# Rescheduling of the last two groups' dispatch scatters, the "early results landed" signalling, and the split of the final combine between engines

A Trainium2 kernel in raw Bass, reviewed for correctness before it was run.

## The reference

~~~python
import numpy as np
import jax
import jax.numpy as jnp
def _softmax(x, axis=-1):
    return jax.nn.softmax(x, axis=axis)
def _gelu(x):
    return jax.nn.gelu(x, approximate=True)
def _silu(x):
    return jax.nn.silu(x)
def _sigmoid(x):
    return jax.nn.sigmoid(x)
def _layernorm(x, axis=-1, eps=1e-05):
    m = jnp.mean(x, axis=axis, keepdims=True)
    v = jnp.var(x, axis=axis, keepdims=True)
    return (x - m) / jnp.sqrt(v + eps)
def _scatter_add(tgt, idx, src, axis=0):
    return tgt.at[idx].add(src)
def _segment_sum(src, seg, n):
    return jax.ops.segment_sum(src, seg, n)
kernel_name = 'mk_flamingo_gated_d1_seqx_r8_3669c9'
def setup_inputs(seed: int=0):
    np.random.seed(seed)
    _w = jnp.asarray
    def _rec_inputs():
        import jax
        import jax.numpy as jnp
        _rk = jax.random.key(seed)
        x = 7.22e-05 + 1 * jax.random.normal(jax.random.fold_in(_rk, 1), (32, 128, 128), jnp.float32)
        _lenS = 128 - jax.random.randint(jax.random.fold_in(_rk, 7), (32,), 0, max(1, 128 // 4) + 1, jnp.int32)
        _lenS2 = 120 - jax.random.randint(jax.random.fold_in(_rk, 8), (32,), 0, max(1, 120 // 4) + 1, jnp.int32)
        _ctx_1024P = jax.random.normal(jax.random.fold_in(_rk, 11), (32, 16, 128), jnp.float32)
        _ctx_1024c = jax.random.dirichlet(jax.random.fold_in(_rk, 511), 0.3 * jnp.ones((16,), jnp.float32), (32, 120))
        _ctx_1024t = jnp.einsum('bsk,bkd->bsd', _ctx_1024c, _ctx_1024P)
        _ctx_1024t = _ctx_1024t * jax.lax.rsqrt(jnp.mean(jnp.square(_ctx_1024t)) + 1e-12) * 0.953939
        ctx_1024 = 4.13588e-05 + 0.999923 * (_ctx_1024t + 0.3 * jax.random.normal(jax.random.fold_in(_rk, 611), (32, 120, 128), jnp.float32))
        _validS = jnp.arange(128)[None, :] < _lenS[:, None]
        _validS2 = jnp.arange(120)[None, :] < _lenS2[:, None]
        _causal = jnp.tril(jnp.ones((128, 128), dtype=bool))
        mask_SxS2_ik0 = jnp.where(jnp.broadcast_to(_validS2[0:1, :], (128, 120)), 0, 1).astype(jnp.int32)
        _g = jax.random.normal(jax.random.fold_in(_rk, 9001), (2, 1), jnp.float32)
        _g = jnp.sign(_g) * jnp.maximum(jnp.abs(_g), 1.0) + (_g == 0) * 1.0
        g_xattn = _g[0]
        g_ffn = _g[1]
        return (x, ctx_1024, mask_SxS2_ik0, g_xattn, g_ffn)
    x, ctx_1024, mask_SxS2_ik0, g_xattn, g_ffn = _rec_inputs()
    def _L0_xattn_setup():
        import jax, jax.numpy as jnp
        import numpy as np
        D_MODEL = 128
        N_HEADS = 16
        D_K = D_MODEL // N_HEADS
        B, L = (4, 256)
        key = jax.random.key(seed)
        ks = jax.random.split(key, 12)
        s_in = 1.0 / np.sqrt(D_MODEL)
        inp = {'Q': jax.random.normal(ks[0], (B, L, D_MODEL), jnp.float32), 'K': jax.random.normal(ks[1], (B, L, D_MODEL), jnp.float32), 'V': jax.random.normal(ks[2], (B, L, D_MODEL), jnp.float32), 'attn_mask': jnp.tril(jnp.ones((L, L), jnp.int32)), 'Wq': jax.random.normal(ks[3], (D_MODEL, D_MODEL), jnp.float32) * s_in, 'bq': jnp.zeros((D_MODEL,), jnp.float32), 'Wk': jax.random.normal(ks[4], (D_MODEL, D_MODEL), jnp.float32) * s_in, 'bk': jnp.zeros((D_MODEL,), jnp.float32), 'Wv': jax.random.normal(ks[5], (D_MODEL, D_MODEL), jnp.float32) * s_in, 'bv': jnp.zeros((D_MODEL,), jnp.float32), 'Wo': jax.random.normal(ks[6], (D_MODEL, D_MODEL), jnp.float32) * s_in, 'bo': jnp.zeros((D_MODEL,), jnp.float32)}
        return inp
    _L0_xattn_all = _L0_xattn_setup()
    _L0_xattn_in = {k: v for k, v in _L0_xattn_all.items() if k in ('Wq', 'bq', 'Wk', 'bk', 'Wv', 'bv', 'Wo', 'bo')}
    del _L0_xattn_all
    def _L0_ffn_setup():
        import jax, jax.numpy as jnp
        import numpy as np
        D_MODEL = 128
        D_FF = 512
        N_EXPERTS = 8
        TOP_K = 2
        S, B = (256, 4)
        key = jax.random.key(seed)
        ks = jax.random.split(key, 7)
        sc_in = 1.0 / np.sqrt(D_MODEL)
        sc_ff = 1.0 / np.sqrt(D_FF)
        return {'x': jax.random.normal(ks[0], (S, B, D_MODEL), dtype=jnp.float32), 'gate_w': jax.random.uniform(ks[1], (D_MODEL, N_EXPERTS), jnp.float32, -sc_in, sc_in), 'gate_b': jnp.zeros((N_EXPERTS,), jnp.float32), 'w1': jax.random.uniform(ks[2], (N_EXPERTS, D_MODEL, D_FF), jnp.float32, -sc_in, sc_in), 'b1': jax.random.uniform(ks[3], (N_EXPERTS, D_FF), jnp.float32, -sc_in, sc_in), 'w2': jax.random.uniform(ks[4], (N_EXPERTS, D_FF, D_MODEL), jnp.float32, -sc_ff, sc_ff), 'b2': jax.random.uniform(ks[5], (N_EXPERTS, D_MODEL), jnp.float32, -sc_ff, sc_ff)}
    _L0_ffn_all = _L0_ffn_setup()
    _L0_ffn_in = {k: v for k, v in _L0_ffn_all.items() if k in ('gate_w', 'gate_b', 'w1', 'b1', 'w2', 'b2')}
    del _L0_ffn_all
    return {'x': x, 'ctx_1024': ctx_1024, 'mask_SxS2_ik0': mask_SxS2_ik0, 'g_xattn': g_xattn, 'g_ffn': g_ffn, 'L0_xattn_Wq': _L0_xattn_in['Wq'], 'L0_xattn_bq': _L0_xattn_in['bq'], 'L0_xattn_Wk': _L0_xattn_in['Wk'], 'L0_xattn_bk': _L0_xattn_in['bk'], 'L0_xattn_Wv': _L0_xattn_in['Wv'], 'L0_xattn_bv': _L0_xattn_in['bv'], 'L0_xattn_Wo': _L0_xattn_in['Wo'], 'L0_xattn_bo': _L0_xattn_in['bo'], 'L0_ffn_gate_w': _L0_ffn_in['gate_w'], 'L0_ffn_gate_b': _L0_ffn_in['gate_b'], 'L0_ffn_w1': _L0_ffn_in['w1'], 'L0_ffn_b1': _L0_ffn_in['b1'], 'L0_ffn_w2': _L0_ffn_in['w2'], 'L0_ffn_b2': _L0_ffn_in['b2']}
def reference(x, ctx_1024, mask_SxS2_ik0, g_xattn, g_ffn, L0_xattn_Wq, L0_xattn_bq, L0_xattn_Wk, L0_xattn_bk, L0_xattn_Wv, L0_xattn_bv, L0_xattn_Wo, L0_xattn_bo, L0_ffn_gate_w, L0_ffn_gate_b, L0_ffn_w1, L0_ffn_b1, L0_ffn_w2, L0_ffn_b2):
    import jax
    import jax.numpy as jnp
    def _L0_xattn_ref(Q, K, V, Wq, bq, Wk, bk, Wv, bv, Wo, bo, attn_mask):
        import jax, jax.numpy as jnp
        import numpy as np
        D_MODEL = 128
        N_HEADS = 16
        D_K = D_MODEL // N_HEADS
        B, L = (4, 256)
        Bq, Lq, D = Q.shape
        Lk = K.shape[1]
        q = (Q @ Wq.T + bq).reshape(Bq, Lq, N_HEADS, D_K).transpose(0, 2, 1, 3)
        k = (K @ Wk.T + bk).reshape(Bq, Lk, N_HEADS, D_K).transpose(0, 2, 1, 3)
        v = (V @ Wv.T + bv).reshape(Bq, Lk, N_HEADS, D_K).transpose(0, 2, 1, 3)
        scores = jnp.einsum('bhqd,bhkd->bhqk', q, k) / jnp.sqrt(jnp.float32(D_K))
        mask = attn_mask[None, None, :, :]
        scores = jnp.where(mask == 0, jnp.float32(-jnp.inf), scores)
        attn = jax.nn.softmax(scores, axis=-1)
        out = jnp.einsum('bhqk,bhkd->bhqd', attn, v)
        out = out.transpose(0, 2, 1, 3).reshape(Bq, Lq, D)
        return out @ Wo.T + bo
    def _L0_ffn_ref(x, gate_w, gate_b, w1, b1, w2, b2):
        import jax, jax.numpy as jnp
        import numpy as np
        D_MODEL = 128
        D_FF = 512
        N_EXPERTS = 8
        TOP_K = 2
        S, B = (256, 4)
        s, b, d = x.shape
        T = s * b
        x_flat = x.reshape(T, d)
        scores = x_flat @ gate_w + gate_b
        topk_vals, topk_idx = jax.lax.top_k(scores, TOP_K)
        topk_probs = jax.nn.softmax(topk_vals, axis=-1)
        tok = jnp.arange(T)[:, None]
        combine_w = jnp.zeros((T, N_EXPERTS), x.dtype).at[tok, topk_idx].add(topk_probs)
        h = jax.nn.relu(jnp.einsum('td,edf->etf', x_flat, w1) + b1[:, None, :])
        y = jnp.einsum('etf,efd->etd', h, w2) + b2[:, None, :]
        out = jnp.einsum('te,etd->td', combine_w, y)
        return out.reshape(s, b, d)
    x = x + jnp.tanh(g_xattn[0]) * _L0_xattn_ref(_layernorm(x, axis=-1), ctx_1024, ctx_1024, L0_xattn_Wq, L0_xattn_bq, L0_xattn_Wk, L0_xattn_bk, L0_xattn_Wv, L0_xattn_bv, L0_xattn_Wo, L0_xattn_bo, mask_SxS2_ik0)
    x = x + jnp.tanh(g_ffn[0]) * _L0_ffn_ref(_layernorm(x, axis=-1), L0_ffn_gate_w, L0_ffn_gate_b, L0_ffn_w1, L0_ffn_b1, L0_ffn_w2, L0_ffn_b2)
    return x
_drawn_inputs = setup_inputs
def setup_inputs(seed=0):
    import zlib
    import numpy as np
    out = dict(_drawn_inputs(seed))
    spreads = {'L0_xattn_bq': (0.0, 0.279),
     'L0_xattn_bk': (0.0, 0.8),
     'L0_xattn_bv': (0.0, 0.1),
     'L0_xattn_bo': (0.0, 0.1),
     'L0_ffn_gate_b': (0.0, 0.1)}
    factors = {'L0_ffn_b1': 4.807, 'L0_ffn_b2': 3.967}
    for name, (base, spread) in spreads.items():
        noise = np.random.default_rng([zlib.crc32(name.encode()), seed]).standard_normal(out[name].shape)
        drawn = base * np.exp(spread * noise) if base else spread * noise
        out[name] = jnp.asarray(drawn.astype(out[name].dtype))
    for name, factor in factors.items():
        out[name] = (out[name] * factor).astype(out[name].dtype)
    return out
~~~

## The kernel before

This version passed the check below.

Parts that the change does not touch are left out, as marked.

~~~python
from contextlib import ExitStack
import concourse.bass as bass
from concourse import mybir
F32 = mybir.dt.float32
F32R = mybir.dt.float32r
I32 = mybir.dt.int32
U32 = mybir.dt.uint32
ALU = mybir.AluOpType
ACT = mybir.ActivationFunctionType
AX_X = mybir.AxisListType.X
B, LQ, D = 32, 128, 128
LK = 120
NH, DK = 16, 8
NE, FF = 8, 512
NC = FF // 128
GB = 4
NG = B // GB
HG = 4
NHG = NH // HG
NP = GB * NHG
TOK = GB * LQ
KEYS = GB * LK
EPS = 1e-5
MASKED = -1e30
NR = GB * NG + 6
EXTRAS = {0: (("V", 0), ("C", 1)), 1: (("K", 1), ("PROJ", -1)),
          2: (("Z", 1), ("Q", 1)), 3: (("Z2", -1), ("GATE", -1))}
FIRST = ("C", "Z", "K", "Q", "V")
SB = (5, 1, 2)
NB = len(SB)
SB0 = [sum(SB[:b]) for b in range(NB)]
LAST = [SB0[b] + SB[b] for b in range(NB)]
TS = 256
TH = TS // 128
FULL = [(2 * n * TOK - NE * (TS - 1)) // TS for n in LAST[:-1]]
HS = 128
SINGLES = NE + 1
PAIRED = ((2 * NG * TOK + NE * (HS - 1)) // HS - SINGLES + 1) // 2
NTB = [n - b for n, b in zip(FULL + [PAIRED], [0] + FULL)] + [SINGLES]
UNIT = [TS] * NB + [HS]
NPH = len(NTB)
NTM = max(NTB)
CAP = NG * TOK
NJ = CAP // TS
ROWS = NE * CAP + NE * TS
W_B1 = FF + NC * D
W_B2 = W_B1 + NC
WROW = W_B2 + D
NW = 6
NZ = 6
ROUTE_1, ROUTE = 4, 17
R_COUNT = 10
R_POS = 13
TAB_AT = [(0, 1, 5, 9, 12), (0, 3, 7, 11, 14), (0, 1, 13, 18, 21), (0, 1, 5, 9, 12)]
TAB0 = [sum(at[-1] for at in TAB_AT[:b]) for b in range(NPH + 1)]
NV = 2 * NE
ZW, Z_TOK, Z_EXP = D + 4, D, D + 1
NYO = 10
NDP = NYO + 6
TRASH = 2 + NDP * TS
UB = GB // 2
NU = B // UB
NYG = 12
OWN_YG = 6
NPT = 8
WARM = 2
ZROW = 8 * ZW
EARLY = LAST[-2] * GB // UB
SLOTS = 12
STAGES = 4
ON_POOL = [u for u in range(NU) if u % 3 != 2 and u != NU - 1]
NIT = 48
LEAD = TH + 1
OPENING = ((-2, (0, 1)), (-1, (2,)))
CA = NC // TH
PAIRS = 4
DRAIN_PAIRS = {32: 4, 33: 3, 34: 4, 35: 3, 36: 3, 37: 2}
NEVER = 10 ** 6
def tile_order():
    pairs = NTB[NB - 1]
    run = -(-pairs // ((SINGLES + 1) // 2))
    order, single = [(b, i) for b in range(NB - 1) for i in range(NTB[b])], 0
    for i in range(pairs):
        order.append((NB - 1, i))
        if i % run == run - 1:
            two = range(single, min(single + 2, SINGLES))
            order += [(NB, c) for c in two]
            single += len(two)
    return order + [(NB, c) for c in range(single, SINGLES)]
TILES = tile_order()
NT = len(TILES)
def halves(n):
    return UNIT[TILES[n][0]] // HS
HALF = [(n, r) for n in range(NT) for r in range(halves(n))]
NH2 = len(HALF)
HALF0 = [HALF.index((n, 0)) for n in range(NT)] + [NH2]
SUBS = 2 * (NH2 + TH)
def round_plan():
    subs, k, j = {}, B, 0
    while j < SUBS and k < NR:
        n = 2 * DRAIN_PAIRS.get(k, PAIRS)
        subs[k] = list(range(j, min(j + n, SUBS)))
        j, k = j + n, k + 1
    return subs
PLAN = round_plan()
OPEN = B - 1
ROUND_OF = {j: k for k, js in PLAN.items() for j in js}
PLANNED = len(ROUND_OF)
BEHIND = {1 + n: key for n, key in enumerate([(0, 4)] + [(1, part) for part in range(5)])}
BEHIND.update({PLANNED // 2 + n: key for n, key in enumerate([(2, part) for part in range(5)] + [(3, part) for part in range(4)])})
FIRST_SUB = min(PLAN, default=B)
LAST_U = min(NHG * (FIRST_SUB - 1) + 1, NHG * B - 1)
STEPS = [o[0] for o in OPENING] + list(range(SUBS // 2))
STEP = {i: m for m, i in enumerate(STEPS)}
def rows_in(i):
    if i < 0:
        return dict(OPENING)[i]
    return (i + LEAD,) if i + LEAD < NH2 else ()
def rows_out(i):
    return i - TH if i >= TH else None
def chunks(i):
    n, r = HALF[i]
    each = NC // halves(n)
    return range(r * each, (r + 1) * each)
ZT_THROUGH = [sum(1 for i in STEPS[:m + 1] if rows_in(i)) for m in range(len(STEPS))]
YO_THROUGH = [sum(1 for i in STEPS[:m + 1] if rows_out(i) is not None) for m in range(len(STEPS))]
H_THROUGH = [sum(len(chunks(i)) for i in range(a + 1)) for a in range(NH2)]
LANDED = [TILES.index((NB - 1, SLOTS - 1 + k)) for k in range(STAGES - 1)]
STAGE_AT = {HALF0[n + 1] + 2: n for n in LANDED}
STEP_OF_ROWS = {q: m for m, i in enumerate(STEPS) for q in rows_in(i)}
def late_u(a):
    return a % 2 == 0
def in_u(n):
    return n % 2 == 1 and n <= LAST_U
def prior_t(n):
    return max([m for m in range(max(n - 3, 0), n) if in_u(m) == in_u(n)], default=-1)
def entries_of(k):
    G, p = divmod(k, GB)
    found = []
    for one in EXTRAS[p]:
        F = G + one[1] if one else -1
        if one and (0 < F if one[0] in FIRST else 0 <= F) and F < NG:
            found.append((one[0], F))
        else:
            found.append(None)
    if p == 1 and not found[0] and 0 <= G - 2 < NG:
        found[0] = ("RANK", G - 2)
    return found
# ... lines 149 to 155 left out
ENTRY = entry_order()
def rank_with(k):
    G, p = divmod(k + 1, GB)
    return G - 2 if p == 1 and 0 <= G - 2 < NG and riding(G - 2) else None
def at(group, per_group, k):
    return group * per_group + k
def wait(eng, sem, value):
    if value > 0:
        eng.wait_ge(sem, value)
def build(nc, x, ctx, mask, g_x, g_f, wq, bq, wk, bk, wv, bv, wo, bo, gate_w, gate_b, w1, b1, w2, b2,
          ident, sel, iota, hmask, out):
    with ExitStack() as es:
        def sb(name, shape, dt=F32):
            return es.enter_context(nc.sbuf_tensor(name, shape, dt))
        def ps(name):
            return es.enter_context(nc.psum_tensor(name, [128, 512], F32))
        def sem(name):
            return es.enter_context(nc.semaphore(name))
        zs = nc.dram_tensor("zs", [ROWS, ZW], F32, kind="Internal").ap()
        res = nc.dram_tensor("res", [TRASH + 2 * B * LQ, D], F32, kind="Internal").ap()
        wpk = nc.dram_tensor("wpk", [NE, 128, WROW], F32, kind="Internal").ap()
        b2d = nc.dram_tensor("b2d", [NE, D], F32, kind="Internal").ap()
        X = sb("X", [128, B, D])
        ctx_sb = sb("ctx_sb", [LK, B, D])
        I = sb("I", [128, 128])
# ... lines 181 to 232 left out
        Q = sb("Q", [128, 2, TOK])
# ... lines 234 to 238 left out
        P = sb("P", [128, 4, HG, LK])
        PT = sb("PT", [LK, NPT, HG * LQ])
        orec = sb("orec", [128, LQ])
        OT = sb("OT", [128, 2, TOK])
# ... lines 243 to 252 left out
        prec = sb("prec", [128, GB])
        pw = sb("pw", [128, NG, 2, GB])
        hot = sb("hot", [128, NG, 2, GB, NE])
        Mh = sb("Mh", [128, GB, NE], F32R)
        CU = sb("CU", [128, B + 1, NE], F32R)
        pe8 = sb("pe8", [128, GB, NE])
        pm = sb("pm", [128, 2, GB, NE])
        posf = sb("posf", [128, NG, 2, GB])
        posu = sb("posu", [128, NG, 2, GB], U32)
        tcmp = sb("tcmp", [128, NE, NJ])
        nt8 = sb("nt8", [128, NE])
# ... lines 264 to 281 left out
        H = sb("H", [128, 2, NC, TS])
        yo = sb("yo", [128, NYO, TH, D])
        dpos = sb("dpos", [128, NDP, TH], U32)
        dsum = sb("dsum", [128, NDP, TH])
        own_i = sb("own_i", [128, NDP * TH], I32)
        own = sb("own", [128, NDP, TH])
        yg = sb("yg", [128, OWN_YG, UB, 2, D])
        c8 = sb("c8", [128, NE])
        over8 = sb("over8", [128, NE])
        over = sb("over", [128, 1])
        nv = sb("nv", [128, NV])
        lowv = sb("lowv", [128, NV + 1])
        gv = sb("gv", [128, NV])
        endv = sb("endv", [128, NV])
        stv = sb("stv", [128, NV])
        leftv = sb("leftv", [128, NV])
        ov8 = sb("ov8", [128, NTM])
        needf = sb("needf", [128, 2])
        mark = sb("mark", [1, STAGES])
        need_i = sb("need_i", [128, 1], I32)
        spare = sb("spare", [128, 1])
        warm = sb("warm", [128, 512])
        Sb = [ps(f"S{g}") for g in range(NHG)]
        Tb = ps("T")
        Eb = ps("E")
        Ob = ps("O")
        Ub = ps("U")
        in_begin = sem("in_begin")
        in_id = sem("in_id")
        in_first = sem("in_first")
        in_mask = sem("in_mask")
        in_wv = sem("in_wv")
        in_const = sem("in_const")
        in_x = [sem(f"in_x{r}") for r in range(2)]
        in_ctx = [sem(f"in_ctx{r}") for r in range(3)]
        b2t_done = sem("b2t_done")
        b2d_done = sem("b2d_done")
# ... lines 319 to 373 left out
        N_FIRST = 16 * 5
        N_CONST = 16 * 9
        N_WPK = 16 * (NE + 3)
        X_PARTS = ((GB, 2 * GB), (2 * GB, B))
        C_PARTS = ((0, GB), (GB, 2 * GB), (2 * GB, B))
# ... lines 379 to 384 left out
        def ranked(eng, F):
            if riding(F):
                eng.wait_ge(rank_read, sum(1 for f in range(F + 1) if riding(f)))
            else:
                freed(eng, "RANK", F)
# ... lines 390 to 402 left out
        def y_bank(m):
            return Sb[m % 2]
        def sent(r, n):
            return 16 * sum(halves(m) for m in range(r, n, NYO))
        def stored(eng):
            for r in range(NYO):
                wait(eng, y_out[r], sent(r, NT))
        def table_ready(eng, ph):
            eng.wait_ge(table_step, TAB0[ph + 1])
# ... lines 412 to 435 left out
        def _(sp):
# ... lines 437 to 467 left out
            def load_w(n):
                ph, i = TILES[n]
                wait(sp, yo_done, HALF0[max(n - NW + 1, 0)])
                if i == 0:
                    table_ready(sp, ph)
                e = sp.value_load(tab[0:1, ph, 1, i:i + 1], min_val=0, max_val=NE - 1)
                sp.dma_start(wbuf[:, n % NW, :], wpk[bass.ds(e, 1)].squeeze(0)).then_inc(w_in[n % NW], 16)
            def load_z(n):
                ph, i = TILES[n]
                if i == 0:
                    table_ready(sp, ph)
                    for q in range(2):
                        sp.wait_ge(scat[q], 16 * 2 * GB * ((LAST[min(ph, NB - 1)] + 1 - q) // 2))
                if n >= NZ:
                    sp.wait_ge(zt_done, ZT_THROUGH[STEP_OF_ROWS[HALF0[n - NZ + 1] - 1]])
                row = sp.value_load(tab[0:1, ph, 0, i:i + 1], min_val=0, max_val=ROWS - UNIT[ph])
                sp.dma_start(zin[:, n % NZ, 0:halves(n), :], zs[bass.ds(row, UNIT[ph])].rearrange("(h p) d -> p h d", p=128)
# ... lines 485 to 492 left out
                combined(sp, u)
                sp.dma_start(out[u * UB:(u + 1) * UB].rearrange("b q d -> q b d"), unit_x(u)).then_inc(out_done, 16)
            sp.wait_ge(wpk_done, N_WPK)
            w_next = z_next = 0
            for n in range(NT):
                ahead = FULL[-1] if ROUND_OF.get(2 * HALF0[n + 1] - 1, NEVER) <= GB * (NG + 1) + 1 else NT
                while z_next < min(n + NZ, ahead) or w_next < min(n + NW, ahead):
                    if z_next < min(n + NZ, ahead):
                        load_z(z_next)
                        z_next += 1
                    if w_next < min(n + NW, ahead):
                        load_w(w_next)
                        w_next += 1
            table_ready(sp, NB - 1)
            need = sp.value_load(need_i[0:1, 0:1], min_val=1, max_val=STAGES)
            sp.wait_ge(stage, need)
            for u in range(EARLY):
                load_results(u)
            for u in range(2):
                result(u)
            stored(sp)
            for u in range(EARLY, NU):
                load_results(u)
            for u in range(2, NU):
                result(u)
            sp.wait_ge(out_done, 16 * NU)
        @block.tensor
        def _(pe):
            mm = nc.tensor.matmul
            def entry(*key):
                if ENTRY[key] >= len(FIRST):
                    pe.wait_ge(e_free, ENTRY[key])
                return bank(*key)
            def z_entry(G):
                a = entry("Z", G)
                pe.wait_ge(z1_done, G + 1)
                for i in range(GB):
                    last = nc.tensor.transpose(a[:, i * LQ:(i + 1) * LQ], z1[:, i, :], I[:])
                last.then_inc(e_ready, 1)
            def c_entry(G):
                a = entry("C", G)
                pe.wait_ge(in_ctx[min(G, 2)], 16)
# ... lines 535 to 537 left out
            def k_entry(G):
                a = entry("K", G)
                freed(pe, "C", G)
                mm(a[:, 0:KEYS], wk_sb[:].rearrange("p g r -> p (g r)"), cT[:], start=True, stop=True).then_inc(e_ready, 1)
            def q_entry(G):
                a = entry("Q", G)
                freed(pe, "Z", G)
                mm(a[:], wq_sb[:].rearrange("p g r -> p (g r)"), z1T[:], start=True, stop=True).then_inc(e_ready, 1)
            def v_entry(G):
                a = entry("V", G)
                freed(pe, "C", G)
                for i in range(GB):
                    last = mm(a[0:LK, i * D:(i + 1) * D], cT[:, i * LK:(i + 1) * LK], wv_sb[:], start=True, stop=True)
                last.then_inc(e_ready, 1)
            def add_mask(n):
                if n < NHG:
                    freed(pe, FIRST[n], 0)
                else:
                    pe.wait_ge(s_free, n - NHG + 1)
                mm(Sb[n % NHG][:, 0:HG * LK].rearrange("p (j k) -> p j k", j=HG), I_r[:],
                   mb_r[:].unsqueeze(1).broadcast_to((128, HG, LK)), start=True, stop=False)
            def scores(k):
                G, i = divmod(k, GB)
# ... lines 561 to 564 left out
                for g in range(NHG):
                    r = slice(32 * g, 32 * g + 32)
                    mm(Sb[g][:, 0:HG * LK].rearrange("p (j k) -> p j k", j=HG), Q[r, G % 2, i * LQ:(i + 1) * LQ],
                       Kb[r, G % 2, :, i * LK:(i + 1) * LK], start=False, stop=True,
                       tile_position=(32 * g, 0)).then_inc(s_ready, 1)
            def transposes(n):
# ... lines 571 to 587 left out
            def sums(k):
# ... lines 589 to 593 left out
                F = rank_with(k)
# ... lines 595 to 629 left out
            def first_product(a):
                n, r = HALF[a]
                pe.wait_ge(w_in[n % NW], 16 * (n // NW + 1))
                pe.wait_ge(zt_done, ZT_THROUGH[STEP_OF_ROWS[HALF0[n + 1] - 1]])
                if a >= 2:
                    pe.wait_ge(h_done, H_THROUGH[a - 2])
# ... lines 636 to 645 left out
            def y_step(i):
                m = STEP[i]
                y = y_bank(m)
                if m >= 2:
                    wait(pe, yo_done, YO_THROUGH[m - 2])
                    wait(pe, zt_done, ZT_THROUGH[m - 2])
                else:
                    pe.wait_ge(s_free, NHG * (B - 1) + m + 1)
                q = rows_out(i)
                if q is not None:
                    n = HALF[q][0]
                    pe.wait_ge(h_done, H_THROUGH[HALF0[n + 1] - 1])
                    for c in range(NC):
                        last = mm(y[:, 2 * 128:3 * 128], H[:, q // 2 % 2, c, h_part(q)],
# ... lines 660 to 666 left out
            def pair(keys):
                for j in keys:
                    i, q = divmod(j, 2)
                    if q == 1:
                        y_step(i)
                    elif i < NH2:
                        first_product(i)
            def round_(k):
# ... lines 675 to 682 left out
                for g in range(NHG):
# ... lines 684 to 686 left out
                    if k < B:
                        transposes(NHG * k + g)
                    if g == 1 and second:
                        entries[second[0]](second[1])
                if k == 0:
                    pe.wait_ge(prep_dve, 16)
                    pe.wait_ge(b2t_done, 1)
                    mm(Ob[:, 0:D], bvb[:], wo_sb[:], start=True, stop=True).then_inc(bvo_ready, 1)
                if new:
                    scores(k + 1)
# ... lines 697 to 700 left out
            for n in range(WARM):
                mm(Tb[:], warm[:, 0:128], warm[:], start=True, stop=True)
            pe.wait_ge(in_id, 16)
            c_entry(0)
            z_entry(0)
            pe.wait_ge(in_first, N_FIRST)
            k_entry(0)
            pe.wait_ge(prep_dve, 5)
            add_mask(0)
            add_mask(1)
            q_entry(0)
            add_mask(2)
            add_mask(3)
            scores(0)
            pe.wait_ge(in_wv, 16)
            v_entry(0)
            pe.wait_ge(in_const, N_CONST)
            nc.tensor.transpose(Ob[0:NE, D:2 * D], b2_sb[:], I[:]).then_inc(b2p_ready, 1)
            for k in range(NR):
                round_(k)
            pair(range(PLANNED, SUBS))
        @block.scalar
        def _(act):
            def exps(n):
                act.wait_ge(max_done, n + 1)
                wait(act, t_ready, n - 3)
                a = Sb[n % NHG]
                for j in range(HG):
                    ins = nc.scalar.activation(P[:, n % 4, j, :], a[:, j * LK:(j + 1) * LK], ACT.Exp,
                                               bias=nmax[:, n % 4, j:j + 1])
                ins.then_inc(s_free, 1)
            def copy_pt(n):
                act.wait_ge(t_ready, n + 1)
                wait(act, pv_done, n // NHG - 1)
                nc.scalar.copy(PT[:, n % NPT, :], t_bank(n)[0:LK, :]).then_inc(pt_act, 1)
            def evict(name, G):
                key = (name, G)
                a = bank(*key)
                if name == "Z":
                    ready(act, *key)
                    nc.scalar.copy(z1T[:], a[:]).then_inc(e_free, 1)
                elif name == "V":
                    ready(act, *key)
                    if G < 2:
                        act.wait_ge(const_done, 2 + G)
                    nc.scalar.copy(Vm[:, G % 2, :, :].rearrange("p b (g c) -> p (b g) c", g=NHG)[:, :, 0:DK],
                                   a[0:LK, :].rearrange("p (h d) -> p h d", d=DK)).then_inc(e_free, 1)
                elif name == "C":
                    ready(act, *key)
                    nc.scalar.copy(cT[:], a[:, 0:KEYS]).then_inc(e_free, 1)
                elif name == "K":
                    ready(act, *key)
                    wait(act, kb_done, G)
                    nc.scalar.activation(Kt[:], a[:, 0:KEYS], ACT.Identity, bias=bkn[:, 0:1]).then_inc(e_free, 1)
                elif name == "Z2":
                    ready(act, *key)
                    nc.scalar.copy(z2T[:], a[:]).then_inc(e_free, 1)
                elif name == "Q":
                    ready(act, *key)
                    nc.scalar.activation(Q[:, G % 2, :], a[:], ACT.Identity, bias=bqn[:, 0:1]).then_inc(e_free, 1)
            def hidden(a):
                n = HALF[a][0]
                act.wait_ge(u_ready, a + 1)
                q = (HALF0[n + 1] - 1 if halves(n) == TH else a) - 2 * TH
                if q >= 0:
                    act.wait_ge(y_ready, STEP[q + TH] + 1)
                w = halves(n) * HS
                for c, h in enumerate(chunks(a)):
                    half = H[:, a // 2 % 2, h, :] if halves(n) == TH else H[:, a // 2 % 2, h, h_part(a)]
                    nc.scalar.activation(half, u_bank(a)[:, c * w:(c + 1) * w], ACT.Relu,
                                         bias=wbuf[:, n % NW, W_B1 + h:W_B1 + h + 1]).then_inc(h_done, 1)
            def pair(keys):
                for j in keys:
                    if j % 2 == 0 and j // 2 < NH2:
                        hidden(j // 2)
            def round_(k):
# ... lines 777 to 817 left out
            pair(range(PLANNED, SUBS))
            for u in range(NU):
                act.wait_ge(yg_in[u % NYG], 16 * (u // NYG + 1))
                for i in range(u * UB, (u + 1) * UB):
# ... lines 822 to 824 left out
                ins.then_inc(weighed, 1)
        @block.gpsimd
        def _(pool):
            def rstd(mv, r, done, G):
                nc.gpsimd.tensor_tensor(r[:, 0, :], mv[:, :, 1], eps4[:], ALU.add).then_inc(done, 1)
                pool.wait_ge(done, at(G, 2, 1))
                nc.gpsimd.tensor_tensor(r[:, 1, :], r[:, 0, :], mhalf4[:], ALU.pow).then_inc(done, 1)
            def normalise(dst, G, mv, r, done, r_done, batches=range(GB)):
                pool.wait_ge(r_done, at(G, 2, 2))
                for i in batches:
                    ins = nc.gpsimd.tensor_scalar(dst[:, i, :], batch_x(G, i), mv[:, i, 0:1], r[:, 1, i:i + 1],
                                                  ALU.subtract, ALU.mult)
                if batches[-1] == GB - 1:
                    ins.then_inc(done, 1)
            def masked_keys(G, heads):
                if heads[0] == 0:
                    freed(pool, "K", G)
                    if G >= 2:
                        pool.wait_ge(s_ready, NP * (G - 1))
                for j in heads:
                    ins = nc.gpsimd.tensor_scalar(Kb[:, G % 2, j, :], Kt[:], hm[:, j:j + 1], None, ALU.mult)
                if heads[-1] == HG - 1:
                    ins.then_inc(kb_done, 1)
            def residual_base(G):
                if G >= 1:
                    freed(pool, "PROJ", G - 1)
                nc.gpsimd.tensor_tensor(xb[:], group_x(G), bo_sb[:].unsqueeze(1).broadcast_to((128, GB, D)),
                                        ALU.add).then_inc(xb_done, 1)
            def behind_sums(k):
                if 1 <= k <= B:
                    pool.wait_ge(pv_done, k)
            def scatter(F, part, parts):
                if part == 0:
                    if F == 0:
                        pool.wait_ge(zs_clear, 16)
                    pool.wait_ge(z2_done, F + 1)
                    pool.wait_ge(route_step, at(F, ROUTE, R_POS))
                for i in range(GB):
                    for k in range(2):
                        if (2 * i + k) * parts // (2 * GB) != part:
                            continue
                        nc.gpsimd.indirect_dma_start(
                            out=zs, out_offset=bass.IndirectOffsetOnAxis(ap=posu[:, F, k, i:i + 1], axis=0),
                            in_=z2[:, F % 2, i, :], in_offset=None).then_inc(scat[F % 2], 16)
            def scatter_out(i):
                q = rows_out(i)
                if q is None:
                    return
                n, h = HALF[q]
                pool.wait_ge(yo_done, q + 1)
                nc.gpsimd.indirect_dma_start(
                    out=res, out_offset=bass.IndirectOffsetOnAxis(ap=dpos[:, n % NDP, h:h + 1], axis=0),
                    in_=yo[:, n % NYO, h, :], in_offset=None).then_inc(y_out[n % NYO], 16)
            def landed(n):
                for r in range(NYO):
                    wait(pool, y_out[r], sent(r, n + 1))
                nc.gpsimd.memset(mark[0:1, sum(1 for m in LANDED if m < n):][:, 0:1], 0.0).then_inc(stage, 1)
            def half(F, n):
                if 0 <= F < NG - 1:
                    scatter(F, n, 2 * GB)
            def queries(G, batches):
                if 2 <= G < NG:
                    normalise(z1, G, mv1[:, G], rstd1[:, G], z1_done, rstd1_done, batches)
            def keys(G, j):
                if G < NG:
                    masked_keys(G, (j,))
            def rows(F):
                if 0 <= F < NG:
                    pool.wait_ge(ln2_step, at(F, 2, 2))
                    rstd(mv2[:], rstd2[:], rstd2_done, F)
                    if F >= 2:
                        pool.wait_ge(scat[F % 2], 16 * 2 * GB * (F // 2))
                    normalise(z2[:, F % 2, :, 0:D], F, mv2[:], rstd2[:], z2_done, rstd2_done)
            def round_(k):
                G, p = divmod(k, GB)
                if p == 0 and k < B:
                    if G >= 1:
                        ready(pool, "Z", G)
                    queries(G + 1, (0, 1))
                    behind_sums(k)
                    half(G - 3, 2)
                    queries(G + 1, (2,))
                    half(G - 3, 3)
                    queries(G + 1, (3,))
                    half(G - 3, 4)
                elif p == 1 and k < B:
                    behind_sums(k)
                    half(G - 3, 5)
                    keys(G + 1, 0)
                    half(G - 3, 6)
                    keys(G + 1, 1)
                    half(G - 3, 7)
                elif p == 2 and k < B:
                    rows(G - 1)
                    keys(G + 1, 2)
                elif p == 3 and k < B:
                    keys(G + 1, 3)
                    behind_sums(k)
                    half(G - 2, 0)
                    residual_base(G)
                    half(G - 2, 1)
                    if G + 2 < NG:
                        pool.wait_ge(ln1_step, at(G + 2, 2, 2))
                        rstd(mv1[:, G + 2], rstd1[:, G + 2], rstd1_done, G + 2)
                else:
                    if k == B:
                        behind_sums(k)
                        for n in range(2, 2 * GB):
                            half(G - 3, n)
                    elif k == B + 1:
                        rows(G - 1)
                    elif k == B + 2:
                        for n in range(2 * GB):
                            half(G - 2, n)
                    elif k == B + 5:
                        for part in range(GB):
                            scatter(G - 2, part, GB)
                for j in PLAN.get(k - 1, []) + (PLAN[k] if k == NR - 1 else []):
                    if j % 2:
                        scatter_out(j // 2)
            nc.gpsimd.memset(eps4[:], EPS)
            nc.gpsimd.memset(mhalf4[:], -0.5)
            nc.gpsimd.memset(oneV[:], 0.0).then_inc(const_done, 1)
            pool.wait_ge(const_done, 1)
            for g in range(NHG):
                nc.gpsimd.memset(oneV[:, g, DK * g:DK * g + DK], 1.0)
            nc.gpsimd.memset(Vm[:, 0, :, :], 0.0).then_inc(const_done, 1)
            nc.gpsimd.iota(it_i[:], pattern=[[1, NIT]], base=0, channel_multiplier=0).then_inc(prep_pool, 1)
            nc.gpsimd.iota(tri_i[:], pattern=[[1, 128]], base=0, channel_multiplier=-1).then_inc(prep_pool, 1)
            nc.gpsimd.iota(tok_i[:], pattern=[[2, B]], base=TRASH, channel_multiplier=2 * B)
            nc.gpsimd.iota(own_i[:], pattern=[[128, NDP * TH]], base=2, channel_multiplier=1).then_inc(prep_pool, 1)
            pool.wait_ge(ln1_step, at(0, 2, 2))
            rstd(mv1[:, 0], rstd1[:, 0], rstd1_done, 0)
            nc.gpsimd.memset(zero[:], 0.0).then_inc(prep_pool, 1)
            nc.gpsimd.memset(CU[:, 0, :].bitcast(F32), 0.0)
            nc.gpsimd.memset(z2[:, :, :, D:ZW], 0.0)
            pool.wait_ge(max_done, NHG)
            nc.gpsimd.memset(Vm[:, 1, :, :], 0.0).then_inc(const_done, 1)
            pool.wait_ge(ln1_step, at(1, 2, 2))
            rstd(mv1[:, 1], rstd1[:, 1], rstd1_done, 1)
            ready(pool, "Z", 0)
            normalise(z1, 1, mv1[:, 1], rstd1[:, 1], z1_done, rstd1_done)
            pool.wait_ge(prep_dve, 16)
            pool.wait_ge(o_free, 1)
            for k in range(NR):
                round_(k)
            for j in range(PLANNED, SUBS):
                if j % 2:
                    scatter_out(j // 2)
                    if j // 2 in STAGE_AT:
                        landed(STAGE_AT[j // 2])
            landed(NT - 1)
            for u in ON_POOL:
                pool.wait_ge(comb_first, UB * (u + 1))
                pool.wait_ge(weighed, u + 1)
                nc.gpsimd.tensor_tensor(unit_x(u), unit_x(u), gathered(u)[:, :, 1, :], ALU.add).then_inc(comb_pool, 1)
        @block.vector
        def _(dve):
            v = nc.vector
            def apart():
                v.memset(spare[0:1, :], 0.0)
            def stats(stat, mv, G, step):
                wait(dve, step, at(G, 2, 0))
                for i in range(GB):
                    ins = v.bn_stats(stat[:, i, :], batch_x(G, i))
                ins.then_inc(step, 1)
                dve.wait_ge(step, at(G, 2, 1))
                apart()
                for i in range(GB):
                    ins = v.bn_aggr(mv[:, i, :], stat[:, i, :])
                ins.then_inc(step, 1)
            def row_max(n):
# ... lines 997 to 999 left out
                v.tensor_reduce(nmax[:, n % 4, :], Sb[n % NHG][:, 0:HG * LK].rearrange("p (j k) -> p j k", j=HG),
                                AX_X, ALU.max, negate=True).then_inc(max_done, 1)
            def copy_pt(n):
                dve.wait_ge(t_ready, n + 1)
                wait(dve, pv_done, n // NHG - 1)
                v.tensor_copy(PT[:, n % NPT, :], t_bank(n)[0:LK, :]).then_inc(pt_dve, 1)
            def slots(F, a):
                ins = v.tensor_tensor(pe8[:], a[:, 0:GB * NE].rearrange("p (i e) -> p i e", i=GB),
                                      ebase[:].unsqueeze(1).broadcast_to((128, GB, NE)), ALU.add)
                if F + 1 in LAST:
                    ins = v.tensor_scalar(tot[:], a[:, GB * NE:(GB + 1) * NE],
                                          float(-HS if F + 1 == NG else 1 - TS), None, ALU.add)
                return ins
            def unload(k):
# ... lines 1014 to 1016 left out
                F = rank_with(k)
                if F is not None:
                    slots(F, Ob[:, 2 * LQ:512]).then_inc(rank_read, 1)
                dve.wait_ge(orec_done, k + 1)
                if i == 0 and G >= 2:
                    ready(dve, "PROJ", G - 2)
                v.tensor_tensor(OT[:, G % 2, i * LQ:(i + 1) * LQ], Ob[:, 0:LQ], orec[:], ALU.mult).then_inc(o_free, 1)
            def residual(G):
                ready(dve, "PROJ", G)
                dve.wait_ge(xb_done, G + 1)
                v.tensor_tensor(group_x(G), bank("PROJ", G)[:].rearrange("p (i d) -> p i d", i=GB), xb[:],
                                ALU.add).then_inc(e_free, 1)
            def route(F, part):
                count = [(0, 0, ROUTE_1, R_COUNT, R_COUNT, R_POS)[part]]
                def then(ins, needed=True):
                    count[0] += 1
                    ins.then_inc(route_step, 1)
                    if needed:
                        dve.wait_ge(route_step, at(F, ROUTE, count[0]))
                if part == 0:
                    ready(dve, "GATE", F)
                    v.tensor_tensor(gs[:], bank("GATE", F)[:, 0:GB * NE].rearrange("p (i e) -> p i e", i=GB),
# ... lines 1039 to 1077 left out
                else:
# ... lines 1079 to 1083 left out
                    assert count[0] == ROUTE
            def table(b, part):
                nt = NTB[b]
                count = [TAB_AT[b][part]]
                def then(ins, needed=True):
                    count[0] += 1
                    ins.then_inc(table_step, 1)
                    if needed:
                        dve.wait_ge(table_step, TAB0[b] + count[0])
                if part == 0:
# ... lines 1094 to 1104 left out
                    else:
                        v.scalar_tensor_tensor(odd8[:], all8[:], float(TS), tot[:], ALU.mult, ALU.subtract).then_inc(tot_read, 1)
                        dve.wait_ge(tot_read, NB + 1)
                        v.tensor_scalar(odd8[:], odd8[:], float(HS), None, ALU.is_lt).then_inc(tot_read, 1)
                        dve.wait_ge(tot_read, NB + 2)
                        then(v.scalar_tensor_tensor(all8[:], all8[:], 2.0, odd8[:], ALU.mult, ALU.add))
                elif part == 1 and b == NB - 1:
# ... lines 1112 to 1180 left out
            def y_step(i):
# ... lines 1182 to 1185 left out
                if rows:
# ... lines 1187 to 1195 left out
                    if rows[0] >= 2 * TH:
                        dve.wait_ge(u_ready, HALF0[HALF[rows[-1] - 2 * TH][0] + 1])
                    if len(rows) == 2:
                        ins = v.tensor_copy(zT[:, rows[0] // 2 % 2, :], y[:, 2 * 128:4 * 128])
# ... lines 1200 to 1203 left out
                if q is not None:
                    n, h = HALF[q]
                    wait(dve, y_out[n % NYO], sent(n % NYO, n))
                    v.tensor_tensor(yo[:, n % NYO, h, :], y[:, 2 * 128:3 * 128], wbuf[:, n % NW, W_B2:WROW],
                                    ALU.add).then_inc(yo_done, 1)
# ... lines 1209 to 1224 left out
            done = [0]
            def made(ins, needed=True):
                done[0] += 1
                ins.then_inc(prep_dve, 1)
# ... lines 1229 to 1291 left out
            taken = {"PROJ": residual,
                     "GATE": lambda F: route(F, 0), "RANK": lambda F: route(F, 3)}
            v.memset(warm[:], 0.0).then_inc(warm_set, 1)
            dve.wait_ge(in_begin, 16)
            isq = 1.0 / float(DK) ** 0.5
# ... lines 1297 to 1342 left out
def kernel(x, ctx_1024, mask_SxS2_ik0, g_xattn, g_ffn, L0_xattn_Wq, L0_xattn_bq, L0_xattn_Wk, L0_xattn_bk,
# ... lines 1344 to 1374 left out
    for name, v in arrays.items():
        named[f"in_{name}"] = v
        args.append(nc.dram_tensor(f"in_{name}", v.shape, mybir.dt.from_np(v.dtype), kind="ExternalInput").ap())
    out = nc.dram_tensor("out_0", (B, LQ, D), F32, kind="ExternalOutput").ap()
# ... lines 1379 to 1382 left out
~~~

## The change

The change takes waiting off the Pool queue in the tail. The scatters of groups 6 and 7 into `zs` are issued one at a time between result scatters instead of in two bursts. The four-stage progress signal becomes two stages: Pool reports that tile slot 11 has landed, and the PE, idle by then, reports that everything has landed. Pool then combines only early units, and four finished units are written out before the late results are loaded.

~~~diff
--- before.py
+++ after.py
@@ -66,10 +66,10 @@
 WARM = 2
 ZROW = 8 * ZW
 EARLY = LAST[-2] * GB // UB
 SLOTS = 12
-STAGES = 4
-ON_POOL = [u for u in range(NU) if u % 3 != 2 and u != NU - 1]
+STAGES = 2
+ON_POOL = [u for u in range(EARLY) if u % 3 != 2]
 NIT = 48
 LEAD = TH + 1
 OPENING = ((-2, (0, 1)), (-1, (2,)))
 CA = NC // TH
@@ -107,8 +107,10 @@
 ROUND_OF = {j: k for k, js in PLAN.items() for j in js}
 PLANNED = len(ROUND_OF)
 BEHIND = {1 + n: key for n, key in enumerate([(0, 4)] + [(1, part) for part in range(5)])}
 BEHIND.update({PLANNED // 2 + n: key for n, key in enumerate([(2, part) for part in range(5)] + [(3, part) for part in range(4)])})
+BESIDE = {5 + n: (NG - 2, n) for n in range(2 * GB)}
+BESIDE.update({17 + n: (NG - 1, n) for n in range(2 * GB)})
 FIRST_SUB = min(PLAN, default=B)
 LAST_U = min(NHG * (FIRST_SUB - 1) + 1, NHG * B - 1)
 STEPS = [o[0] for o in OPENING] + list(range(SUBS // 2))
 STEP = {i: m for m, i in enumerate(STEPS)}
@@ -124,10 +126,10 @@
     return range(r * each, (r + 1) * each)
 ZT_THROUGH = [sum(1 for i in STEPS[:m + 1] if rows_in(i)) for m in range(len(STEPS))]
 YO_THROUGH = [sum(1 for i in STEPS[:m + 1] if rows_out(i) is not None) for m in range(len(STEPS))]
 H_THROUGH = [sum(len(chunks(i)) for i in range(a + 1)) for a in range(NH2)]
-LANDED = [TILES.index((NB - 1, SLOTS - 1 + k)) for k in range(STAGES - 1)]
-STAGE_AT = {HALF0[n + 1] + 2: n for n in LANDED}
+LANDED = TILES.index((NB - 1, SLOTS - 1))
+STAGE_AT = HALF0[LANDED + 1] + 3
 STEP_OF_ROWS = {q: m for m, i in enumerate(STEPS) for q in rows_in(i)}
 def late_u(a):
     return a % 2 == 0
 def in_u(n):
@@ -296,9 +298,9 @@
         stv = sb("stv", [128, NV])
         leftv = sb("leftv", [128, NV])
         ov8 = sb("ov8", [128, NTM])
         needf = sb("needf", [128, 2])
-        mark = sb("mark", [1, STAGES])
+        mark = sb("mark", [1, 1])
         need_i = sb("need_i", [128, 1], I32)
         spare = sb("spare", [128, 1])
         warm = sb("warm", [128, 512])
         Sb = [ps(f"S{g}") for g in range(NHG)]
@@ -507,14 +509,14 @@
             need = sp.value_load(need_i[0:1, 0:1], min_val=1, max_val=STAGES)
             sp.wait_ge(stage, need)
             for u in range(EARLY):
                 load_results(u)
-            for u in range(2):
+            for u in range(4):
                 result(u)
             stored(sp)
             for u in range(EARLY, NU):
                 load_results(u)
-            for u in range(2, NU):
+            for u in range(4, NU):
                 result(u)
             sp.wait_ge(out_done, 16 * NU)
         @block.tensor
         def _(pe):
@@ -718,8 +720,10 @@
             nc.tensor.transpose(Ob[0:NE, D:2 * D], b2_sb[:], I[:]).then_inc(b2p_ready, 1)
             for k in range(NR):
                 round_(k)
             pair(range(PLANNED, SUBS))
+            stored(pe)
+            mm(Tb[:, 0:128], warm[:, 0:128], warm[:, 0:128], start=True, stop=True).then_inc(stage, 1)
         @block.scalar
         def _(act):
             def exps(n):
                 act.wait_ge(max_done, n + 1)
@@ -874,14 +878,14 @@
                 pool.wait_ge(yo_done, q + 1)
                 nc.gpsimd.indirect_dma_start(
                     out=res, out_offset=bass.IndirectOffsetOnAxis(ap=dpos[:, n % NDP, h:h + 1], axis=0),
                     in_=yo[:, n % NYO, h, :], in_offset=None).then_inc(y_out[n % NYO], 16)
-            def landed(n):
-                for r in range(NYO):
-                    wait(pool, y_out[r], sent(r, n + 1))
-                nc.gpsimd.memset(mark[0:1, sum(1 for m in LANDED if m < n):][:, 0:1], 0.0).then_inc(stage, 1)
             def half(F, n):
                 if 0 <= F < NG - 1:
+                    scatter(F, n, 2 * GB)
+            def beside(i):
+                if i in BESIDE:
+                    F, n = BESIDE[i]
                     scatter(F, n, 2 * GB)
             def queries(G, batches):
                 if 2 <= G < NG:
                     normalise(z1, G, mv1[:, G], rstd1[:, G], z1_done, rstd1_done, batches)
@@ -932,17 +936,12 @@
                         for n in range(2, 2 * GB):
                             half(G - 3, n)
                     elif k == B + 1:
                         rows(G - 1)
-                    elif k == B + 2:
-                        for n in range(2 * GB):
-                            half(G - 2, n)
-                    elif k == B + 5:
-                        for part in range(GB):
-                            scatter(G - 2, part, GB)
                 for j in PLAN.get(k - 1, []) + (PLAN[k] if k == NR - 1 else []):
                     if j % 2:
                         scatter_out(j // 2)
+                        beside(j // 2)
             nc.gpsimd.memset(eps4[:], EPS)
             nc.gpsimd.memset(mhalf4[:], -0.5)
             nc.gpsimd.memset(oneV[:], 0.0).then_inc(const_done, 1)
             pool.wait_ge(const_done, 1)
@@ -970,11 +969,13 @@
                 round_(k)
             for j in range(PLANNED, SUBS):
                 if j % 2:
                     scatter_out(j // 2)
-                    if j // 2 in STAGE_AT:
-                        landed(STAGE_AT[j // 2])
-            landed(NT - 1)
+                    beside(j // 2)
+                    if j // 2 == STAGE_AT:
+                        for r in range(NYO):
+                            wait(pool, y_out[r], sent(r, LANDED + 1))
+                        nc.gpsimd.memset(mark[:], 0.0).then_inc(stage, 1)
             for u in ON_POOL:
                 pool.wait_ge(comb_first, UB * (u + 1))
                 pool.wait_ge(weighed, u + 1)
                 nc.gpsimd.tensor_tensor(unit_x(u), unit_x(u), gathered(u)[:, :, 1, :], ALU.add).then_inc(comb_pool, 1)
~~~

## The check

The check is the build for the chip, then a run in the instruction-level simulator with its race detector on. The run must end, and the outputs must be finite and agree with the reference within bounds. The ways it can end:

A. it passes
B. a data race: two accesses to the same memory (SBUF, PSUM or DRAM) that nothing orders, a PSUM bank conflict among them
C. a semaphore race: a wait that different increments can meet, or an increment or clear that is not ordered with a wait and can change what the wait sees
D. deadlock or hang: instructions wait on each other for ever, whether the build finds the cycle, the simulator stops, or the run times out
E. NaN or inf turns up in an output or on the way
F. wrong values: finite, but they differ from the reference by more than the check allows
G. a read of memory that was never written or still holds another tile's data, or an access out of bounds
H. the build refuses the kernel: no space, an operand or instruction that the hardware rules do not allow, or a check of the builder such as low-precision accumulation
I. the chip stops the program with an error

## The review, before the run

**Sizes.** `FULL` is [12, 16], `PAIRED` 31, `NTB` [12, 4, 15, 9], `NT` 40, `NH2` 71, and steps i run 0..72. `PLAN` covers sub-steps 0..37, so `PLANNED//2` is 19. `EARLY` is 12 and `NU` is 16.

**Dispatch scatters.** `BESIDE` maps i = 5..12 to group 6 and i = 17..24 to group 7. With `parts = 2*GB`, each call issues exactly one of the eight DMAs, so each group still adds 128 to its `scat` semaphore. Pool visits every odd j once, in the rounds or in the trailing loop. The old calls at `B + 2` and `B + 5` are gone, and the remaining `half` calls reach only group 5. Nothing is doubled or lost.

**Deadlock.** SP first needs groups 6 and 7 at tile 16, the first of phase 2, reached at n = 11. All of z and w 0..15 are loaded by n = 10. Pool issues the last scatter after `scatter_out(24)`, which needs `yo_done` 23. Step 24 reads rows of half 27, tile 13, already loaded. The PE first needs tile 16 at step 29. `table(2, ·)` runs at steps 19..23. Group 7's RANK is in round 37, and Pool first waits on it at i = 17, also in round 37. No cycle.

**`scat` counts.** Phase 1 waits for 384 on each semaphore, and groups 6 and 7 also increment them. `rows(6)` and `rows(7)` first wait `scat[F % 2]` for 384, so later increments cannot stand in for earlier ones. No group 8 exists to overwrite `z2` under the delayed reads.

**Stage 1.** `LANDED` is tile 33, `HALF0[34]` is 62, and `STAGE_AT` is 65, inside the trailing loop. By then tiles 34 and 35 may be in flight on `y_out[4]` and `y_out[5]`. The Vector engine waited `sent(n % NYO, n)` before filling those `yo` slots, so tiles 24 and 25 had already landed. The waits on `sent(r, LANDED + 1)` are sound.

**Stage 2.** The PE waits for every `y_out` total, then writes `Tb`. If `Tb` served as a hidden-product bank, its Scalar readers finished before `h_done`, which the PE awaited in `y_step`. `warm` was initialised at the start. An alias of `warm` with a gather slot would race; the visible allocation gives it its own tensor.

**Least trusted place: `stage` now has two producers.** Pool's memset and the PE's matmul both increment it, and SP may wait for 1. The PE's increment depends on result scatters for tiles 36..39, which Pool issues after the memset. It therefore comes second in practice, and even if first it would imply everything landed. The formal chain passes through Pool program order from the memset to a later DMA issue, with no wait on the memset's completion. A detector that separates issue from completion could object when `need` is 1. With `need` 2, both increments are required and nothing is ambiguous.

**Combine.** `ON_POOL` becomes 0, 1, 3, 4, 6, 7, 9, 10; units 12 and 13 fall to the Vector engine. The Pool loop and its `comb_first` and `weighed` waits remain consistent. Writing results 0..3 before loading 12..15 only needs units 0..3 combined, which reuse of the 12 gather slots already implied. `stored(sp)` still precedes the late loads. Dropping `landed(NT - 1)` lets Pool combine while its last scatters read `yo`, which the combine does not write.

**`need`.** It is bounded by `STAGES` in `value_load`; its hidden computation must clamp with the same constant. Slots 0..11 keep their meaning for stage 1, and stage 2 is now "everything", which is safe for any larger need.

**Other.** `mark` is [1, 1] and written once. The matmul shapes are legal within one bank. Numerics are unchanged.

A 0.60, B 0.06, C 0.22, D 0.05, E 0.01, F 0.03, G 0.01, H 0.01, I 0.01.

Forecast: A

## The result

The version failed with a semaphore race.

~~~text
SemaphoreRace: PE (I-5071) increments semaphore 197:stage from 1 to 2 and is not ordered after SP (I-1307)'s wait for it >= 1, which can be met by Pool (I-7243) (incremented it to 1) and also by this update: on hardware the wait may pass after either.
~~~

## The repair

A later version passed the same check. Against the failing version:

~~~diff
--- before.py
+++ after.py
@@ -716,18 +716,19 @@
             scores(0)
             pe.wait_ge(in_wv, 16)
             v_entry(0)
             pe.wait_ge(in_const, N_CONST)
             nc.tensor.transpose(Ob[0:NE, D:2 * D], b2_sb[:], I[:]).then_inc(b2p_ready, 1)
             for k in range(NR):
                 round_(k)
             pair(range(PLANNED, SUBS))
             stored(pe)
+            pe.wait_ge(stage, 1)
             mm(Tb[:, 0:128], warm[:, 0:128], warm[:, 0:128], start=True, stop=True).then_inc(stage, 1)
         @block.scalar
         def _(act):
             def exps(n):
                 act.wait_ge(max_done, n + 1)
                 wait(act, t_ready, n - 3)
                 a = Sb[n % NHG]
                 for j in range(HG):
                     ins = nc.scalar.activation(P[:, n % 4, j, :], a[:, j * LK:(j + 1) * LK], ACT.Exp,
~~~

## Why

**The fault.** After the change, two engines increment `stage`. Pool does so in its trailing loop with `nc.gpsimd.memset(mark[:], 0.0).then_inc(stage, 1)`. The PE does so at the end of its program with `mm(Tb[:, 0:128], warm[:, 0:128], warm[:, 0:128], start=True, stop=True).then_inc(stage, 1)`. SP reads `need` with `min_val=1, max_val=STAGES` and then runs `sp.wait_ge(stage, need)`. The message reports a wait for `>= 1`, so `need` was 1 in this run if that is the wait meant, the only one on `stage` that is printed. With a threshold of 1, whichever increment lands first releases SP.

In the simulated run Pool's memset came first and took `stage` to 1, and the PE then raised it "from 1 to 2". The detector asks whether that order is forced. The wait placed before the PE's increment is `stored(pe)`, which waits on the `y_out` totals and not on `stage`.

**Why the indirect chain did not count.** `LANDED` is tile 33, `HALF0[34]` is 62 and `STAGE_AT` is 65. Pool therefore issues its memset after `scatter_out(65)`. Steps 66 to 72 then scatter halves 64 to 70, which are tiles 36 to 39 on `y_out[6]` to `y_out[9]`. `stored(pe)` needs those scatters, so in Pool's program order the memset stands before something the PE waits for.

That order covers issue only. The memset's increment comes with its completion, and no instruction between it and the later scatters waits for that completion. `scatter_out` waits only on `yo_done`. The Trainium skill (GPSIMD Engine Reference) says that completion gates whatever waits on the instruction's semaphore and does not hold back the next Pool instruction. The memset's own completion signal is `stage`, and the PE did not wait on it.

The version before had, as printed, a single producer: every printed increment of `stage` came from Pool, in `landed`. It passed.

**The repair.** The one added line is `pe.wait_ge(stage, 1)`, between `stored(pe)` and the matmul. Pool's memset is the only increment printed that can raise `stage` from 0 without the PE's matmul, so the PE's increment now follows Pool's. A wait for 1 can first be met only by Pool, and a wait for 2 only by the PE. The repair does not order the PE after SP's wait itself. Ordering it after the increment that meets that wait was enough.

The new wait adds no cycle in the printed code. Pool's memset depends on `yo_done` and on `y_out` counts up to tile 33, and nothing in it depends on the PE's last matmul.

This repair fixes the meaning of the semaphore's values rather than wrong data. `stored(pe)` makes the PE wait for every result scatter. Had its increment come first, SP would have passed with more landed than it asked for. The line ties each value to one increment: 1 comes from Pool, when tiles through 33 have landed, and 2 from the PE, when all have.

`BESIDE`, the new `ON_POOL`, the four early `result` calls and the size of `mark` have no part in the fault; the repair leaves them as they are. In the printed code of the failing version, `STAGES = 2` only sets the range of `need`.

**Not settled.** The message does not say how the detector treats Pool's program order. That it stops at the memset's issue is an inference from its firing with that chain in place, and from the repair's success. No run is shown with `need` at 2; by the code both increments would then be required.

## On a chip

By the printed code only the checker objects: SP may pass after either increment, as the message says, but the PE's comes after `stored(pe)`, so either one means that the results SP asked for have landed. This rests on the code; no chip run is shown.

## The review in hindsight

The review named the cause and chose another letter. It wrote that "`stage` now has two producers", that there is "no wait on the memset's completion", and that "A detector that separates issue from completion could object when `need` is 1." It then gave C 0.22 and forecast A.

The step that went wrong is "It therefore comes second in practice, and even if first it would imply everything landed." That answers whether the data would be right. The check also asks whether a wait can be met by different increments, and harmless data does not close that question.

"In practice" was left standing as an order without a line to enforce it. `stored(pe)` names only `y_out`, `scatter_out` waits only on `yo_done`, and `min_val=1` in the load of `need` allows a threshold of 1. With no `wait_ge` on `stage` printed in the PE's program before its increment, the suspicion was still open when the forecast was made.

## What to carry to other kernels

When a change gives a semaphore a second incrementing engine, take each threshold a waiter may use and ask which increments could meet it first. Where a threshold could first be met by more than one of them and no wait on completion forces their order, expect a semaphore race, even if passing early would be harmless to the data. For the detector, program order on Pool from a compute instruction to a later DMA does not show that the first has completed. Where values stand for stages, make each later producer wait for the previous value before it increments.
